# Embedding lookups, pairwise dot products and a three-layer top network

A Trainium2 kernel in raw Bass, and a series of changes to it. Each change is traced through the code, then its result is given.

The kernel handles 2048 samples in eight chunks of 256, and SP, ACT, DVE and PE each walk the same list `PLAN` of steps in their own queues, while Pool runs its own loop of gathers. Sixteen fields are gathered by Pool and transposed on PE (T), ten small tables are looked up by one-hot matmuls (O), and ACT copies both into a ring of three `et` tiles. PE forms dot products per sample (G), ACT copies them to `gram`, and DMAs (D) rearrange them into `zt_raw`. The split into high and low parts (Z) feeds the first layer (K, with X for the dense input), which is followed by the second (M) and the third (Y). Counting semaphores such as `g_copied`, `z_in`, `zt_split`, `h1_sums` and `et_copied` order the engines, and in chunk 0, `spare`, `raw` and `gram` first serve as staging for the tables, and `spare` and `raw` also for weights.

## The inputs

The reference program's inputs, by name, type and shape:

~~~text
r_dense_features: float32 [2048, 128]
ids: int32 [2048, 26]
tbl_0: float32 [12500, 128]
tbl_1: float32 [1000, 128]
tbl_2: float32 [1250, 128]
tbl_3: float32 [1000, 128]
tbl_4: float32 [1000, 128]
tbl_5: float32 [1000, 128]
tbl_6: float32 [1000, 128]
tbl_7: float32 [12500, 128]
tbl_8: float32 [12500, 128]
tbl_9: float32 [125000, 128]
tbl_10: float32 [1000, 128]
tbl_11: float32 [1250, 128]
tbl_12: float32 [1000, 128]
tbl_13: float32 [12500, 128]
tbl_14: float32 [1000, 128]
tbl_15: float32 [1250, 128]
tbl_16: float32 [1000, 128]
tbl_17: float32 [1000, 128]
tbl_18: float32 [12500, 128]
tbl_19: float32 [12500, 128]
tbl_20: float32 [1000, 128]
tbl_21: float32 [12500, 128]
tbl_22: float32 [12500, 128]
tbl_23: float32 [1000, 128]
tbl_24: float32 [1250, 128]
tbl_25: float32 [1000, 128]
W_top1: float32 [607, 512]
b_top1: float32 [512]
W_top2: float32 [512, 256]
b_top2: float32 [256]
W_top3: float32 [256, 1]
~~~

## The kernel

This version passes the check below.

~~~python
from contextlib import ExitStack
from itertools import accumulate
import concourse.bass as bass
from concourse import mybir
B, F, D = 2048, 26, 128
H1, H2 = 512, 256
NPAIR = F * (F - 1) // 2
ONE_HOT = (1, 3, 4, 5, 6, 10, 12, 14, 16, 17)
ROWS = 1000
GATHERED = tuple(f for f in range(F) if f not in ONE_HOT)
NO, NG = len(ONE_HOT), len(GATHERED)
COLUMNS = GATHERED + ONE_HOT
CH = 256
NCH = B // CH
TILES = CH // 128
GROUPS = CH // 4
FW = F + 1
KT = 8
KP = ROWS // KT
SPLIT = KP // 16 * 16
TILE_W = 128 * FW
ET_TILES = 3
PHASE = [(step[0], int(step[1:])) for step in (
    "T0 O5 Y0 G4 G5 O6 G6 G7 T1 O7 D0 D1 D2 O8 T2 X0 D3 D4 D5 D6 D7 D8 O9 T3 Z0 K0 O0 T4 G0 G1 O1 G2 G3 Z1 T5 O2 K1 "
    "T6 Z2 O3 K2 T7 O4 M0").split()]
AHEAD = 5
LAST_SP, LAST_ACT, LAST_POOL = (0, 1), (2,), (3,)
G_STEPS = 8
def later(kind, n):
    if kind == "O" and n < AHEAD:
        return 1
    if kind in "Y":
        return -2
    return -1 if kind in "DZXKMY" or kind == "G" and n >= G_STEPS // 2 else 0
PLAN = [(kind, p + later(kind, n), n) for p in range(-1, NCH + 2) for kind, n in PHASE
        if 0 <= p + later(kind, n) < NCH]
SIZES = (4, 4, 4, 4)
FIELD_AT = list(accumulate(SIZES, initial=0))
TR_TABLES = max(SIZES)
TR_HALF = len(SIZES)
TR_SLOTS = TILES * TR_HALF
PAIRS = (NO + 1) // 2
G_BANKS = 4
G_GROUPS = GROUPS // G_BANKS
ID_RING = 2
OH_RING = 12
ROW_RING = 6
STAGES = 5
def ends_pair(n):
    return n % 2 == 1 or n == NO - 1
STARTED = [x for x in PLAN if x[0] == "T" or x[0] == "O" and x[2] % 2 == 0]
SLOT = {x: i for i, x in enumerate(STARTED)}
EMPTIED = {(kind, c, n - n % 2 if kind == "O" else n): i for i, (kind, c, n) in enumerate(
    x for x in PLAN if x[0] == "T" or x[0] == "O" and ends_pair(x[2]))}
BLOCKS = ((6, 4, 0, 0), (14, 4, 0, 80), (10, 4, 1, 0), (0, 2, 1, 64), (22, 2, 1, 116), (24, 2, 1, 124),
          (2, 2, 2, 0), (4, 2, 2, 48), (18, 4, 2, 92))
KZ = 3
ZW = KZ * 128
W_READY = 1 + 2 * (KZ + 2)
BIAS_ROW = ZW - 1
QUARTERS = 4
ET_BANKS = 4
LANDED = [16 * QUARTERS * sum(block[2] == part for block in BLOCKS) for part in range(KZ)]
def z_inputs():
    rows = [-1] * ZW
    for i0, n, part, at in BLOCKS:
        for j in range(i0 + 1, FW):
            for i in range(i0, i0 + n):
                r = part * 128 + at + (j - i0 - 1) * n + i - i0
                if j == F:
                    rows[r] = D + COLUMNS[i]
                elif j > i:
                    a, b = sorted((COLUMNS[i], COLUMNS[j]))
                    rows[r] = D + F + a * (F - 1) - a * (a - 1) // 2 + b - a - 1
    return rows
def rows_use(c, n):
    i = c * TR_SLOTS + n
    landed = sum(16 * SIZES[j % TR_HALF] for j in range(i % ROW_RING, i + 1, ROW_RING))
    return i % ROW_RING, landed
def wait(eng, sem, value):
    if value > 0:
        eng.wait_ge(sem, value)
def dlrm_tower(nc, dense_t, ids_gather, ids_one_hot, tables, w1_dense, w1_z, w2, b2, w3, out):
    f32, f32r, i32 = mybir.dt.float32, mybir.dt.float32r, mybir.dt.int32
    ALU, ACT = mybir.AluOpType, mybir.ActivationFunctionType
    ctx = ExitStack()
    with ctx:
        def sb(name, shape, dt=f32):
            return ctx.enter_context(nc.sbuf_tensor(name, shape, dt))
        def banks(name, n):
            return [ctx.enter_context(nc.psum_tensor(f"{name}{i}", [128, 512], f32)) for i in range(n)]
        def sem(name):
            return ctx.enter_context(nc.semaphore(name))
        ident = sb("ident", [128, 128])
        first_row = sb("first_row", [128, 1])
        table_hi = sb("table_hi", [128, NO, KT, D], f32r)
        table_lo = sb("table_lo", [128, NO, KT, D], f32r)
        idx = sb("idx", [128, NCH * TILES * NG], i32)
        rows = sb("rows", [128, ROW_RING, TR_TABLES, D])
        idb = sb("idb", [128, ID_RING, 2, CH], i32)
        one_hot = sb("one_hot", [128, OH_RING, CH], f32r)
        xt = [sb(f"xt{i}", [128, CH]) for i in range(2)]
        et = sb("et", [128, ET_TILES * TILE_W])
        gram = sb("gram", [128, GROUPS * F])
        zt_raw = sb("zt_raw", [128, KZ, CH])
        x_parts = [sb(f"x_{part}", [128, CH], f32r) for part in ("hi", "lo")]
        zt_parts = [sb(f"zt_{part}", [128, KZ, CH], f32r) for part in ("hi", "lo")]
        h1_parts = [sb(f"h1_{part}", [128, H1 // 128, CH], f32r) for part in ("hi", "lo")]
        h2 = sb("h2", [128, H2 // 128, CH])
        y = h2[0:1, 0, :]
        spare = et[:, (ET_TILES - 1) * TILE_W:]
        raw = sb("raw", [128, 1024])
        W = KT * D
        staging = [spare[:, i * W:(i + 1) * W] for i in range(3)] + \
            [raw[:, i * W:(i + 1) * W] for i in range(STAGES - 4)] + [gram[:, 0:W]]
        table = [staging[n % STAGES].rearrange("p (k d) -> p k d", k=KT) for n in range(NO)]
        flat_h2, flat_z = [t[:, :, :].rearrange("p a b -> p (a b)") for t in (h2, zt_raw)]
        w1_raw = [flat_h2, flat_z[:, 0:H1], raw[:, 0:H1], spare[:, W:W + H1]]
        w1_again = raw[:, H1:2 * H1]
        w2_raw = spare[:, 0:W]
        w1_parts = [sb(f"w1_{part}", [128, 1 + KZ, H1], f32r) for part in ("hi", "lo")]
        w2_parts = [sb(f"w2_{part}", [128, H1 // 128, H2], f32r) for part in ("hi", "lo")]
        w3s = sb("w3s", [128, H2 // 128])
        b2s = sb("b2s", [128, H2 // 128])
        et_ps = banks("et_ps", ET_BANKS)
        g_ps = banks("g_ps", 2)
        m_ps = banks("m_ps", 2)
        idx_in = [sem(f"idx_in{i}") for i in range(2)]
        idb_in = [sem(f"idb_in{i}") for i in range(ID_RING)]
        table_in = [sem(f"table_in{n}") for n in range(NO)]
        xt_in = [sem(f"xt_in{i}") for i in range(2)]
        w_in = [sem(f"w_in{i}") for i in range(KZ + 3)]
        consts = sem("consts")
        table_hi_done = sem("table_hi_done")
        table_lo_done = sem("table_lo_done")
        w_ready = sem("w_ready")
        one_set = sem("one_set")
        z_in = [sem(f"z_in{n}") for n in range(KZ)]
        z_in_late = [sem(f"z_in_late{n}") for n in range(KZ)]
        g_cleared = sem("g_cleared")
        rows_in = [sem(f"rows_in{j}") for j in range(ROW_RING)]
        oh_ready = sem("oh_ready")
        oh_used = sem("oh_used")
        t_done = sem("t_done")
        et_copied = sem("et_copied")
        xt_copied = sem("xt_copied")
        g_done = sem("g_done")
        g_copied = sem("g_copied")
        zt_hi_done = sem("zt_hi_done")
        zt_split = sem("zt_split")
        x_hi_done = sem("x_hi_done")
        x_split = sem("x_split")
        h1_sums = sem("h1_sums")
        h1_hi_done = sem("h1_hi_done")
        h1_split = sem("h1_split")
        h2_sums = sem("h2_sums")
        h2_done = sem("h2_done")
        y_sums = sem("y_sums")
        y_copied = sem("y_copied")
        y_out = sem("y_out")
        waits_apart = sem("waits_apart")
        block = ctx.enter_context(nc.Block())
        def apart(eng):
            eng.sem_inc(waits_apart, 1)
        def et_tile(tile):
            return et[:, tile % ET_TILES * TILE_W:(tile % ET_TILES + 1) * TILE_W]
        def et_fields(tile, f, n):
            return et_tile(tile).rearrange("d (b f) -> d f b", f=FW)[:, f:f + n, :]
        def move_block(eng, c, n, quarters, landed=z_in):
            i0, width, part, at = BLOCKS[n]
            for q in quarters:
                src = gram[32 * q + i0 + 1:32 * q + FW, i0 * GROUPS:(i0 + width) * GROUPS]
                dst = zt_raw[at:at + width * (F - i0), part, q * GROUPS:(q + 1) * GROUPS]
                eng.dma_start(dst, src.rearrange("j (i g) -> j i g", i=width)).then_inc(landed[part], 16)
        def await_gram(eng, c):
            eng.wait_ge(g_copied, (c + 1) * G_BANKS)
            eng.wait_ge(one_set, 1)
            wait(eng, zt_split, c * KZ)
        @block.sync
        def _(sp):
            def load_ids(pair):
                c, i = divmod(pair, PAIRS)
                before, half = divmod(pair - ID_RING, PAIRS)
                wait(sp, oh_ready, (before * NO + min(2 * half + 2, NO)) * KT)
                n = min(2, NO - 2 * i)
                src = ids_one_hot[c:c + 1, 2 * i:2 * i + n, :]
                sp.dma_start(idb[:, pair % ID_RING, 0:n, :], src.broadcast_to([128, n, CH]))\
                    .then_inc(idb_in[pair % ID_RING], 16)
            def load_dense(c):
                wait(sp, xt_copied, c - 1)
                wait(sp, x_split, c - 1)
                sp.dma_start(xt[c % 2][:, :], dense_t[:, c * CH:(c + 1) * CH]).then_inc(xt_in[c % 2], 16)
            first = TILES * NG
            sp.dma_start(idx[:, 0:first], ids_gather[:, 0:first]).then_inc(idx_in[0], 16)
            load_ids(0)
            for n, f in enumerate(ONE_HOT):
                if n >= STAGES:
                    sp.wait_ge(table_lo_done, n - STAGES + 1)
                src = tables[f].rearrange("(p k) d -> p k d", k=KT)
                sp.dma_start(table[n][0:SPLIT], src[0:SPLIT]).then_inc(table_in[n], 16)
                sp.dma_start(table[n][SPLIT:KP], src[SPLIT:KP]).then_inc(table_in[n], 16)
                if n == 1:
                    load_ids(1)
                if n == 4:
                    load_dense(0)
                if n in (5, 7, NO - 1):
                    load_ids({5: 2, 7: 3}.get(n, PAIRS - 1))
            loaded = PAIRS
            sp.dma_start(idx[:, first:], ids_gather[:, first:]).then_inc(idx_in[1], 16)
            load_dense(1)
            sp.wait_ge(table_lo_done, 9)
            sp.dma_start(w1_raw[0], w1_dense[0:D, :]).then_inc(w_in[0], 16)
            sp.dma_start(w1_again, w1_dense[D:, :]).then_inc(w_in[0], 16)
            for k in range(KZ):
                sp.dma_start(w1_raw[1 + k], w1_z[k * 128:(k + 1) * 128, :]).then_inc(w_in[1 + k], 16)
            sp.dma_start(w2_raw.rearrange("p (k n) -> p k n", n=H2), w2.rearrange("(k p) n -> p k n", p=128))\
                .then_inc(w_in[KZ + 1], 16)
            sp.dma_start(b2s[:, :], b2).then_inc(w_in[KZ + 2], 16)
            sp.dma_start(w3s[:, :], w3).then_inc(w_in[KZ + 2], 16)
            for kind, c, n in PLAN:
                if kind == "O" and ends_pair(n):
                    pair = c * PAIRS + n // 2 + ID_RING
                    if loaded <= pair < NCH * PAIRS:
                        load_ids(pair)
                        if pair % PAIRS == 0 and pair // PAIRS >= 2:
                            load_dense(pair // PAIRS)
                if kind == "D":
                    if n == 0:
                        await_gram(sp, c)
                    move_block(sp, c, n, range(QUARTERS) if c < NCH - 1 else LAST_SP)
        @block.gpsimd
        def _(pool):
            nc.gpsimd.memset(ident[:, :], 0.0).then_inc(consts, 1)
            nc.gpsimd.iota(first_row[:, :], [[0, 1]], base=0, channel_multiplier=KT,
                           allow_small_or_imprecise_dtypes=True).then_inc(consts, 1)
            pool.wait_ge(consts, 2)
            nc.gpsimd.affine_select(out=ident[:, :], in_=ident[:, :], compare_op=ALU.not_equal, fill=1.0,
                                    base=0, pattern=[[-1, 128]], channel_multiplier=1).then_inc(consts, 1)
            pool.wait_ge(idx_in[0], 16)
            for i in range(NCH * TR_SLOTS):
                if i == TR_SLOTS:
                    pool.wait_ge(idx_in[1], 16)
                wait(pool, t_done, i - ROW_RING + 1)
                apart(pool)
                tile, j = divmod(i, TR_HALF)
                for n in range(SIZES[j]):
                    k = FIELD_AT[j] + n
                    nc.gpsimd.indirect_dma_start(
                        out=rows[:, i % ROW_RING, n, :], out_offset=None, in_=tables[GATHERED[k]],
                        in_offset=bass.IndirectOffsetOnAxis(idx[:, tile * NG + k:tile * NG + k + 1], 0))\
                        .then_inc(rows_in[i % ROW_RING], 16)
            if LAST_POOL:
                await_gram(pool, NCH - 1)
                for n in range(len(BLOCKS)):
                    move_block(pool, NCH - 1, n, LAST_POOL, z_in_late)
        @block.scalar
        def _(act):
            def table_hi_part(n):
                act.wait_ge(table_in[n], 32)
                nc.scalar.copy(table_hi[0:KP, n], table[n][0:KP]).then_inc(table_hi_done, 1)
            for n in range(STAGES):
                table_hi_part(n)
            for kind, c, n in PLAN:
                if kind == "O" and n == 0:
                    wait(act, g_done, (c - 1) * G_BANKS + G_BANKS // 2)
                    if c == 1:
                        act.wait_ge(table_lo_done, NO)
                        act.wait_ge(w_ready, W_READY)
                    act.wait_ge(xt_in[c % 2], (c // 2 + 1) * 16)
                    for t in range(TILES):
                        last = nc.scalar.copy(et_fields(TILES * c + t, F, 1)[:, 0, :].rearrange("d (q g) -> d q g", q=4),
                                              xt[c % 2][:, :].rearrange("d (q t g) -> d t q g", q=4, t=TILES)[:, t])
                    last.then_inc(xt_copied, 1)
                if kind == "O" and ends_pair(n):
                    act.wait_ge(oh_used, (c * NO + n + 1) * KT)
                    held = n % 2 + 1
                    src = et_ps[SLOT["O", c, n - n % 2] % ET_BANKS][:, 0:held * CH]\
                        .rearrange("d (f t b) -> d t f b", f=held, t=TILES)
                    for t in range(TILES):
                        last = nc.scalar.copy(et_fields(TILES * c + t, NG + n - n % 2, held), src[:, t])
                    last.then_inc(et_copied, 1)
                if kind == "O" and c == 0 and n + STAGES < NO:
                    table_hi_part(n + STAGES)
                if kind == "T":
                    act.wait_ge(t_done, c * TR_SLOTS + n + 1)
                    tile, j = divmod(c * TR_SLOTS + n, TR_HALF)
                    src = et_ps[SLOT["T", c, n] % ET_BANKS][:, 0:SIZES[j] * 128]
                    nc.scalar.copy(et_fields(tile, FIELD_AT[j], SIZES[j]),
                                   src.rearrange("d (f b) -> d f b", f=SIZES[j])).then_inc(et_copied, 1)
                if kind == "G" and n % 2 == 1:
                    bank = n // 2
                    act.wait_ge(g_done, c * G_BANKS + bank + 1)
                    if c == 0 and n == 1:
                        act.wait_ge(table_lo_done, NO)
                    if c > 0 and n == 1:
                        for part in range(KZ):
                            act.wait_ge(z_in[part], c * LANDED[part])
                    dst = gram[:, :].rearrange("p (f g) -> p g f", f=F)[:, bank * G_GROUPS:(bank + 1) * G_GROUPS, :]
                    src = g_ps[bank % 2][:, 0:G_GROUPS * F].rearrange("p (g f) -> p g f", f=F)
                    nc.scalar.copy(dst, src).then_inc(g_copied, 1)
                if kind == "D" and c == NCH - 1 and LAST_ACT:
                    if n == 0:
                        await_gram(act, c)
                    move_block(act, c, n, LAST_ACT)
                if kind == "Z":
                    if c == NCH - 1 and LAST_POOL:
                        late = LANDED[n] * len(LAST_POOL) // QUARTERS
                        act.wait_ge(z_in_late[n], late)
                        act.wait_ge(z_in[n], (c + 1) * LANDED[n] - late)
                    else:
                        act.wait_ge(z_in[n], (c + 1) * LANDED[n])
                    if c == 0:
                        act.wait_ge(w_ready, W_READY)
                    wait(act, h1_sums, 2 * c)
                    nc.scalar.copy(zt_parts[0][:, n, :], zt_raw[:, n, :]).then_inc(zt_hi_done, 1)
                if kind == "K" and n == KZ - 1:
                    if c == 0:
                        act.wait_ge(w_ready, W_READY)
                        act.wait_ge(w_in[KZ + 2], 32)
                    wait(act, h2_sums, c)
                    for half in range(2):
                        act.wait_ge(h1_sums, 2 * c + half + 1)
                        nc.scalar.activation(h1_parts[0][:, 2 * half:2 * half + 2, :],
                                             m_ps[half][:, :].rearrange("p (m b) -> p m b", m=2), ACT.Relu)\
                            .then_inc(h1_hi_done, 1)
                if kind == "M":
                    act.wait_ge(h2_sums, c + 1)
                    wait(act, y_out, c * 16)
                    for m in range(2):
                        last = nc.scalar.activation(h2[:, m, :], m_ps[0][:, m * CH:(m + 1) * CH], ACT.Relu,
                                                    bias=b2s[:, m:m + 1])
                    last.then_inc(h2_done, 1)
                if kind == "Y":
                    act.wait_ge(y_sums, c + 1)
                    nc.scalar.copy(y, m_ps[1][0:1, 0:CH]).then_inc(y_copied, 1)
                    act.wait_ge(y_copied, c + 1)
                    act.dma_start(out[:, c * CH:(c + 1) * CH], y).then_inc(y_out, 16)
            act.wait_ge(y_out, NCH * 16)
        @block.vector
        def _(dve):
            for bank in g_ps:
                nc.vector.memset(bank[:, 0:G_GROUPS * F], 0.0).then_inc(g_cleared, 1)
            def split_parts(parts, src, hi_done, count, done):
                hi, lo = parts
                nc.vector.tensor_copy(hi, src).then_inc(hi_done, 1)
                dve.wait_ge(hi_done, count)
                nc.vector.tensor_tensor(lo, src, hi.bitcast(f32), ALU.subtract).then_inc(done, 1)
            def table_lo_part(n):
                dve.wait_ge(table_hi_done, n + 1)
                nc.vector.tensor_tensor(table_lo[0:KP, n], table[n][0:KP], table_hi[0:KP, n].bitcast(f32),
                                        ALU.subtract).then_inc(table_lo_done, 1)
            def build(unit):
                c, n = divmod(unit, NO)
                pair = c * PAIRS + n // 2
                if n % 2 == 0:
                    dve.wait_ge(idb_in[pair % ID_RING], (pair // ID_RING + 1) * 16)
                for k in range(KT):
                    at = unit * KT + k
                    wait(dve, oh_used, at - OH_RING + 1)
                    nc.vector.tensor_scalar(one_hot[0:KP, at % OH_RING, :], idb[0:KP, pair % ID_RING, n % 2, :],
                                            first_row[0:KP, 0:1], float(k), ALU.subtract, ALU.is_equal)\
                        .then_inc(oh_ready, 1)
                if unit + 1 < NO:
                    table_lo_part(unit + 1)
            def split_weights(k):
                if k == 0:
                    dve.wait_ge(w_in[0], 32)
                    nc.vector.tensor_tensor(w1_raw[0], w1_raw[0], w1_again, ALU.add).then_inc(w_ready, 1)
                    dve.wait_ge(w_ready, 1)
                else:
                    dve.wait_ge(w_in[k], 16)
                if k <= KZ:
                    split_parts([t[:, k, :] for t in w1_parts], w1_raw[k], w_ready, 2 * k + 2, w_ready)
                else:
                    split_parts([t[:, :, :] for t in w2_parts], w2_raw.rearrange("p (k n) -> p k n", n=H2),
                                w_ready, 2 * k + 2, w_ready)
            nc.vector.memset(zt_raw[96:128, KZ - 1, :], 1.0).then_inc(one_set, 1)
            dve.wait_ge(consts, 3)
            table_lo_part(0)
            build(0)
            for kind, c, n in PLAN:
                if kind == "O" and c * NO + n + 1 < NCH * NO:
                    build(c * NO + n + 1)
                if kind == "G" and c == 0 and n < 4:
                    for k in ((0, 1), (2,), (3,), (4,))[n]:
                        split_weights(k)
                if kind == "G" and n == 7:
                    wait(dve, h1_sums, 2 * c)
                    dve.wait_ge(xt_in[c % 2], (c // 2 + 1) * 16)
                    split_parts([t[:, :] for t in x_parts], xt[c % 2][:, :], x_hi_done, c + 1, x_split)
                if kind == "Z":
                    dve.wait_ge(zt_hi_done, c * KZ + n + 1)
                    nc.vector.tensor_tensor(zt_parts[1][:, n, :], zt_raw[:, n, :], zt_parts[0][:, n, :].bitcast(f32),
                                            ALU.subtract).then_inc(zt_split, 1)
                if kind == "K" and n == KZ - 1:
                    for half in range(2):
                        dve.wait_ge(h1_hi_done, 2 * c + half + 1)
                        hi, lo = [t[:, 2 * half:2 * half + 2, :] for t in h1_parts]
                        nc.vector.scalar_tensor_tensor(lo, m_ps[half][:, :].rearrange("p (m b) -> p m b", m=2), 0.0,
                                                       hi.bitcast(f32), ALU.max, ALU.subtract).then_inc(h1_split, 1)
        @block.tensor
        def _(pe):
            pe.wait_ge(consts, 3)
            def first_layer(c, k):
                for m in range(4):
                    for a, b in ((0, 0), (1, 0), (0, 1)):
                        rhs = zt_parts[b][:, k - 1, :] if k else x_parts[b][:, :]
                        last = nc.tensor.matmul(m_ps[m // 2][:, m % 2 * CH:(m % 2 + 1) * CH],
                                                w1_parts[a][:, k, m * 128:(m + 1) * 128], rhs,
                                                start=k == m % 2 == 0 and (a, b) == (0, 0),
                                                stop=k == KZ and m % 2 == 1 and (a, b) == (0, 1))
                    if k == KZ and m % 2 == 1:
                        last.then_inc(h1_sums, 1)
            for kind, c, n in PLAN:
                if (kind == "T" or kind == "O" and n % 2 == 0) and SLOT[kind, c, n] >= ET_BANKS:
                    pe.wait_ge(et_copied, EMPTIED[STARTED[SLOT[kind, c, n] - ET_BANKS]] + 1)
                if kind == "T":
                    place, landed = rows_use(c, n)
                    ps = et_ps[SLOT["T", c, n] % ET_BANKS]
                    pe.wait_ge(rows_in[place], landed)
                    for k in range(SIZES[n % TR_HALF]):
                        last = nc.tensor.transpose(ps[:, k * 128:(k + 1) * 128], rows[:, place, k, :], ident[:, :])
                    last.then_inc(t_done, 1)
                if kind == "O":
                    ps = et_ps[SLOT["O", c, n - n % 2] % ET_BANKS]
                    for k in range(KT):
                        at = (c * NO + n) * KT + k
                        pe.wait_ge(oh_ready, at + 1)
                        for part in (table_hi, table_lo):
                            last = nc.tensor.matmul(ps[:, n % 2 * CH:(n % 2 + 1) * CH], part[0:KP, n, k, :],
                                                    one_hot[0:KP, at % OH_RING, :], start=k == 0 and part is table_hi,
                                                    stop=k == KT - 1 and part is table_lo)
                        last.then_inc(oh_used, 1)
                if kind == "G":
                    bank = n // 2
                    if c == 0 and n == 0:
                        pe.wait_ge(g_cleared, 2)
                    if n % (G_STEPS // 2) == 0:
                        slot = (n // (G_STEPS // 2) + 1) * TR_HALF - 1
                        pe.wait_ge(et_copied, max(EMPTIED["T", c, slot], EMPTIED["O", c, (NO - 1) // 2 * 2]) + 1)
                        pe.wait_ge(xt_copied, c + 1)
                    if n % 2 == 0:
                        wait(pe, g_copied, c * G_BANKS + bank - 1)
                    e = et_tile(TILES * c + n // (G_STEPS // 2))
                    for i in range(GROUPS // G_STEPS):
                        grp = n * GROUPS // G_STEPS + i
                        for q in range(4):
                            at, col = (32 * q + grp % 32) * FW, grp % G_GROUPS * F
                            last = nc.tensor.matmul(g_ps[bank % 2][32 * q:32 * q + FW, col:col + F], e[:, at:at + FW],
                                                    e[:, at:at + F], start=True, stop=True)
                    if n % 2 == 1:
                        last.then_inc(g_done, 1)
                if kind == "X":
                    if c == 0:
                        pe.wait_ge(w_ready, W_READY)
                    pe.wait_ge(x_split, c + 1)
                    wait(pe, h1_split, 2 * c)
                    wait(pe, y_copied, c)
                    first_layer(c, 0)
                if kind == "K":
                    pe.wait_ge(zt_split, c * KZ + n + 1)
                    first_layer(c, n + 1)
                if kind == "M":
                    for m in range(2):
                        for k in range(4):
                            if m == 0 and k == 0:
                                pe.wait_ge(h1_split, 2 * c + 1)
                            if m == 0 and k == 2:
                                pe.wait_ge(h1_split, 2 * c + 2)
                            for a, b in ((0, 0), (1, 0), (0, 1)):
                                last = nc.tensor.matmul(m_ps[0][:, m * CH:(m + 1) * CH],
                                                        w2_parts[a][:, k, m * 128:(m + 1) * 128],
                                                        h1_parts[b][:, k, :],
                                                        start=k == 0 and (a, b) == (0, 0),
                                                        stop=k == 3 and (a, b) == (0, 1))
                    last.then_inc(h2_sums, 1)
                if kind == "Y":
                    pe.wait_ge(h2_done, c + 1)
                    for k in range(H2 // 128):
                        last = nc.tensor.matmul(m_ps[1][0:1, 0:CH], w3s[:, k:k + 1], h2[:, k, :],
                                                start=k == 0, stop=k == H2 // 128 - 1)
                    last.then_inc(y_sums, 1)
def kernel(**inputs):
    import numpy as np
    import concourse.bacc as bacc
    from concourse.bass_utils import run_bass_kernel_spmd
    nc = bacc.Bacc("TRN2", target_bir_lowering=False, num_devices=1)
    arrays = {}
    def give(name, a):
        a = np.ascontiguousarray(a)
        arrays[name] = a
        return nc.dram_tensor(name, a.shape, mybir.dt.from_np(a.dtype), kind="ExternalInput").ap()
    ids = np.asarray(inputs["ids"])
    gather = ids[:, list(GATHERED)].reshape(NCH, QUARTERS, TILES, 32, NG).transpose(1, 3, 0, 2, 4)\
        .reshape(128, NCH * TILES * NG)
    one_hot = ids[:, list(ONE_HOT)].reshape(NCH, QUARTERS, TILES, 32, NO).transpose(0, 4, 2, 1, 3).reshape(NCH, NO, CH)
    w1 = np.asarray(inputs["W_top1"])
    z_rows = np.array(z_inputs())
    w1_z = np.zeros((ZW, H1), w1.dtype)
    w1_z[z_rows >= 0] = w1[z_rows[z_rows >= 0]]
    w1_z[BIAS_ROW] = np.asarray(inputs["b_top1"])
    args = [
        give("dense_t", np.asarray(inputs["r_dense_features"]).T),
        give("ids_gather", gather),
        give("ids_one_hot", one_hot),
        [give(f"tbl_{f}_in", np.asarray(inputs[f"tbl_{f}"])) for f in range(F)],
        give("w1_dense", np.concatenate([w1[:D], w1[D + F + NPAIR:]])),
        give("w1_z", w1_z),
        give("w2", np.asarray(inputs["W_top2"])),
        give("b2", np.asarray(inputs["b_top2"]).reshape(H2 // 128, 128).T),
        give("w3", np.asarray(inputs["W_top3"]).reshape(H2 // 128, 128).T),
    ]
    out = nc.dram_tensor("out", (1, B), mybir.dt.float32, kind="ExternalOutput").ap()
    dlrm_tower(nc, *args, out)
    r = run_bass_kernel_spmd(nc, [arrays], core_ids=[0])
    return r.results[0]["out"].reshape(B, 1)
~~~

## The check

Each version is built for the chip and then run in the instruction-level simulator with its race detector on. The run must end, and the outputs must be finite and agree with the reference within bounds. A version can fail by a data race (a PSUM bank conflict among them), a semaphore race, a deadlock, NaN or inf, wrong values, a read of memory that it has not written, or a refusal by the build. The simulator fills memory that was never written with NaN and refuses most reads of bytes that still belong to an earlier tile.

## Change 1, to the kernel above

~~~diff
--- before.py
+++ after.py
@@ -21,16 +21,14 @@
 TILE_W = 128 * FW
 ET_TILES = 3
 PHASE = [(step[0], int(step[1:])) for step in (
-    "T0 O5 Y0 G4 G5 O6 G6 G7 T1 O7 D0 D1 D2 O8 T2 X0 D3 D4 D5 D6 D7 D8 O9 T3 Z0 K0 O0 T4 G0 G1 O1 G2 G3 Z1 T5 O2 K1 "
-    "T6 Z2 O3 K2 T7 O4 M0").split()]
+    "T0 O5 G4 G5 O6 G6 G7 T1 X0 O7 D0 D1 O8 T2 Z0 D2 K0 O9 T3 D3 D4 D5 Z1 K1 G0 G1 T4 D6 O0 G2 G3 D7 O1 T5 D8 "
+    "O2 Z2 T6 K2 O3 T7 O4 M0 Y0").split()]
 AHEAD = 5
 LAST_SP, LAST_ACT, LAST_POOL = (0, 1), (2,), (3,)
 G_STEPS = 8
 def later(kind, n):
     if kind == "O" and n < AHEAD:
         return 1
-    if kind in "Y":
-        return -2
     return -1 if kind in "DZXKMY" or kind == "G" and n >= G_STEPS // 2 else 0
 PLAN = [(kind, p + later(kind, n), n) for p in range(-1, NCH + 2) for kind, n in PHASE
         if 0 <= p + later(kind, n) < NCH]
~~~

The change reorders PHASE, spreading the D steps among the X, Z, K, G and O steps, and runs Y0 right after M0 in the same phase instead of a phase later. Two things are to be checked: whether SP can issue D6, D7 and D8 while ACT waits on z_in at G1, and whether m_ps[1] and h2 are free of earlier users when Y0 takes them.

At G1 of chunk c ACT executes `act.wait_ge(z_in[part], c * LANDED[part])`, which needs D6 to D8 of chunk c-1, all behind G1 in `PLAN`. On SP, D6 and D7 carry no wait, since `await_gram` is called only for n = 0. Before D8 stands `load_ids` at O1, which wants `oh_ready` at ((c+1)*10+2)*8. DVE builds that second unit at its O0 and needs four of the eight `oh_used` increments from PE's O0. PE's O0 takes the bank of O8, four starts earlier, T4 takes T1's, G0 waits for the copies of T3 and O9, and K1 in front of it needs Z1's. ACT makes all of these copies before G1, so SP reaches D8 while ACT waits.

K2 fills `m_ps[1]`. PE's M waits for `h1_split` at 2c+2, which DVE raises after ACT's second Relu through `h1_hi_done`, so both reads precede Y. Y waits for `h2_done`, ACT writes `y` after `y_sums`, the next M waits for `y_out`, and the next X for `y_copied`. Every reuse is ordered.

Verdict: it passes the check.

Result: the version passed the check.

## Change 2, on top of change 1

~~~diff
--- before.py
+++ after.py
@@ -21,8 +21,8 @@
 TILE_W = 128 * FW
 ET_TILES = 3
 PHASE = [(step[0], int(step[1:])) for step in (
-    "T0 O5 G4 G5 O6 G6 G7 T1 X0 O7 D0 D1 O8 T2 Z0 D2 K0 O9 T3 D3 D4 D5 Z1 K1 G0 G1 T4 D6 O0 G2 G3 D7 O1 T5 D8 "
-    "O2 Z2 T6 K2 O3 T7 O4 M0 Y0").split()]
+    "T0 O5 G4 G5 O6 G6 G7 T1 X0 O7 D0 D1 D2 O8 T2 D3 D4 D5 D6 D7 D8 O9 T3 Z0 K0 G0 G1 T4 O0 Z1 G2 G3 K1 O1 T5 "
+    "O2 T6 Z2 O3 K2 T7 O4 M0 Y0").split()]
 AHEAD = 5
 LAST_SP, LAST_ACT, LAST_POOL = (0, 1), (2,), (3,)
 G_STEPS = 8
@@ -44,6 +44,7 @@
 OH_RING = 12
 ROW_RING = 6
 STAGES = 5
+GRAMS = 1
 def ends_pair(n):
     return n % 2 == 1 or n == NO - 1
 STARTED = [x for x in PLAN if x[0] == "T" or x[0] == "O" and x[2] % 2 == 0]
~~~

The change reorders PHASE so that all D steps precede Z0 and G0 to G3 fall among O0, Z1 and K1, and it defines the constant GRAMS. Two things are to be checked: whether PE can finish G3 without any step that ACT makes only after its g_done wait at O0, and whether all D reads of gram have landed before ACT overwrites it at G1.

At O0 of chunk c ACT executes `wait(act, g_done, (c - 1) * G_BANKS + G_BANKS // 2)`, so it needs G3 of chunk c-1, which stands behind O0. PE's steps up to there are K0, G0, G1, T4, O0, G2, G3. K0 needs Z0. G0 needs the copies of T3 and O9. T4 takes T1's bank and O0 takes O8's, emptied at O9. G2 needs `g_copied` at (c-1)*4, reached at the preceding G7. ACT makes all of these before O0. K1, which needs Z1, comes after G3. For c = 1 ACT also wants `w_ready` at 11, and DVE adds the last of it at G2 and G3 without ACT. PE finishes G3.

Each chunk makes 8, 16 and 12 moves into the three parts, so `LANDED` is 128, 256 and 192. ACT's G1 of chunk c waits for c times these. The moves of chunk c wait for `g_copied` at (c+1)*4, so none can pad the sum. The Trainium skill's page "DMA: Bandwidth & Descriptors" says that the full 16 means landed data; the full total therefore covers every read of `gram`.

Verdict: it passes the check.

Result: the version passed the check.

## Change 3, to the kernel above

~~~diff
--- before.py
+++ after.py
@@ -20,20 +20,27 @@
 SPLIT = KP // 16 * 16
 TILE_W = 128 * FW
 ET_TILES = 3
-PHASE = [(step[0], int(step[1:])) for step in (
+PHASE = (
     "T0 O5 Y0 G4 G5 O6 G6 G7 T1 O7 D0 D1 D2 O8 T2 X0 D3 D4 D5 D6 D7 D8 O9 T3 Z0 K0 O0 T4 G0 G1 O1 G2 G3 Z1 T5 O2 K1 "
-    "T6 Z2 O3 K2 T7 O4 M0").split()]
+    "T6 Z2 O3 K2 T7 O4 M0").split()
+LAST = (
+    "T0 O5 Y0 G4 G5 O6 G6 G7 T1 O7 D0 D1 D2 O8 T2 X0 D3 D4 D5 D6 D7 D8 O9 T3 Z0 K0 T4 G0 G1 G2 G3 Z1 T5 K1 "
+    "Z2 K2 T6 M0 y0 T7").split()
+TAIL = (
+    "G4 G5 G6 G7 D0 D1 D2 D3 D4 D5 D6 D7 D8 X0 Z0 K0 Z1 K1 Z2 K2 M0 y0").split()
 AHEAD = 5
-LAST_SP, LAST_ACT, LAST_POOL = (0, 1), (2,), (3,)
+MOVES = ("SSSS",) * 9
+LAST_MOVES = ("SSAA", "SSAP", "SSAA", "SSAP", "SSAA", "SSAP", "SSAA", "SSAP", "SSAA")
 G_STEPS = 8
 def later(kind, n):
     if kind == "O" and n < AHEAD:
         return 1
     if kind in "Y":
         return -2
-    return -1 if kind in "DZXKMY" or kind == "G" and n >= G_STEPS // 2 else 0
-PLAN = [(kind, p + later(kind, n), n) for p in range(-1, NCH + 2) for kind, n in PHASE
-        if 0 <= p + later(kind, n) < NCH]
+    return -1 if kind in "DZXKMYy" or kind == "G" and n >= G_STEPS // 2 else 0
+PLAN = [(step[0].upper(), p + later(step[0], int(step[1:])), int(step[1:])) for p in range(-1, NCH + 1)
+        for step in (PHASE if p < NCH - 1 else LAST if p < NCH else TAIL)
+        if 0 <= p + later(step[0], int(step[1:])) < NCH]
 SIZES = (4, 4, 4, 4)
 FIELD_AT = list(accumulate(SIZES, initial=0))
 TR_TABLES = max(SIZES)
@@ -172,6 +179,10 @@
                 src = gram[32 * q + i0 + 1:32 * q + FW, i0 * GROUPS:(i0 + width) * GROUPS]
                 dst = zt_raw[at:at + width * (F - i0), part, q * GROUPS:(q + 1) * GROUPS]
                 eng.dma_start(dst, src.rearrange("j (i g) -> j i g", i=width)).then_inc(landed[part], 16)
+        def quarters_of(engine, c, n):
+            return [q for q in range(QUARTERS) if (MOVES if c < NCH - 1 else LAST_MOVES)[n][q] == engine]
+        def landed_late(part):
+            return sum(16 * len(quarters_of("P", NCH - 1, n)) for n, block in enumerate(BLOCKS) if block[2] == part)
         def await_gram(eng, c):
             eng.wait_ge(g_copied, (c + 1) * G_BANKS)
             eng.wait_ge(one_set, 1)
@@ -227,7 +238,7 @@
                 if kind == "D":
                     if n == 0:
                         await_gram(sp, c)
-                    move_block(sp, c, n, range(QUARTERS) if c < NCH - 1 else LAST_SP)
+                    move_block(sp, c, n, quarters_of("S", c, n))
         @block.gpsimd
         def _(pool):
             nc.gpsimd.memset(ident[:, :], 0.0).then_inc(consts, 1)
@@ -249,10 +260,9 @@
                         out=rows[:, i % ROW_RING, n, :], out_offset=None, in_=tables[GATHERED[k]],
                         in_offset=bass.IndirectOffsetOnAxis(idx[:, tile * NG + k:tile * NG + k + 1], 0))\
                         .then_inc(rows_in[i % ROW_RING], 16)
-            if LAST_POOL:
-                await_gram(pool, NCH - 1)
-                for n in range(len(BLOCKS)):
-                    move_block(pool, NCH - 1, n, LAST_POOL, z_in_late)
+            await_gram(pool, NCH - 1)
+            for n in range(len(BLOCKS)):
+                move_block(pool, NCH - 1, n, quarters_of("P", NCH - 1, n), z_in_late)
         @block.scalar
         def _(act):
             def table_hi_part(n):
@@ -298,17 +308,14 @@
                     dst = gram[:, :].rearrange("p (f g) -> p g f", f=F)[:, bank * G_GROUPS:(bank + 1) * G_GROUPS, :]
                     src = g_ps[bank % 2][:, 0:G_GROUPS * F].rearrange("p (g f) -> p g f", f=F)
                     nc.scalar.copy(dst, src).then_inc(g_copied, 1)
-                if kind == "D" and c == NCH - 1 and LAST_ACT:
+                if kind == "D":
                     if n == 0:
                         await_gram(act, c)
-                    move_block(act, c, n, LAST_ACT)
+                    move_block(act, c, n, quarters_of("A", c, n))
                 if kind == "Z":
-                    if c == NCH - 1 and LAST_POOL:
-                        late = LANDED[n] * len(LAST_POOL) // QUARTERS
-                        act.wait_ge(z_in_late[n], late)
-                        act.wait_ge(z_in[n], (c + 1) * LANDED[n] - late)
-                    else:
-                        act.wait_ge(z_in[n], (c + 1) * LANDED[n])
+                    late = landed_late(n) if c == NCH - 1 else 0
+                    wait(act, z_in_late[n], late)
+                    act.wait_ge(z_in[n], (c + 1) * LANDED[n] - late)
                     if c == 0:
                         act.wait_ge(w_ready, W_READY)
                     wait(act, h1_sums, 2 * c)
~~~

The change gives the last two phases their own step lists, LAST and TAIL, and deals the quarters of each block to SP, ACT and Pool by MOVES and LAST_MOVES. Two things are to be checked: whether PLAN holds every step of every chunk exactly once in a workable order, and whether the z_in and z_in_late waits at Z match the moves issued on each engine.

`PLAN` uses PHASE for p = -1 to 6, LAST for 7 and TAIL for 8. O0 to O4 run one chunk ahead, so PHASE yields them for chunks 0 to 7 and LAST omits them. LAST holds T, O5 to O9 and G0 to G3 of chunk 7, with G4 to G7, D, X, Z, K and M of chunk 6; TAIL holds the latter for chunk 7. `Y0` is offset by -2 and `y0` by -1: PHASE gives chunks 0 to 4, LAST gives 5 and 6, TAIL gives 7. X of chunk 6 waits for `y_copied` at 6, after `Y0` in LAST; X of chunk 7 waits for 7, after `y0`. Every step occurs once, and X of chunks 6 and 7 stands behind the Y that it needs. ACT's `await_gram`, now run at D0 of every chunk, needs its own G7 and the previous chunk's Z2, both ahead of D0.

For the last chunk Pool moves one quarter of blocks 1, 3, 5 and 7, so `landed_late` is 16, 32 and 16. SP and ACT make 7, 14 and 11 moves, adding 112, 224 and 176 to `z_in`. These equal 128-16, 256-32 and 192-16, what Z expects. In earlier chunks SP makes all four quarters and `late` is 0. The waits match the moves.

Verdict: it passes the check.

Result: the version passed the check.

## Change 4, on top of change 3

~~~diff
--- before.py
+++ after.py
@@ -21,21 +21,21 @@
 TILE_W = 128 * FW
 ET_TILES = 3
 PHASE = (
-    "T0 O5 Y0 G4 G5 O6 G6 G7 T1 O7 D0 D1 D2 O8 T2 X0 D3 D4 D5 D6 D7 D8 O9 T3 Z0 K0 O0 T4 G0 G1 O1 G2 G3 Z1 T5 O2 K1 "
-    "T6 Z2 O3 K2 T7 O4 M0").split()
+    "O5 G4 G5 G6 G7 T0 O6 D0 D1 D2 D3 X0 O7 T1 D4 D5 D6 O8 Z0 D7 D8 K0 T2 O9 Z1 T3 K1 Z2 G0 G1 O0 G2 G3 "
+    "K2 T4 O1 T5 M0 O2 Y0 O3 T6 O4 T7").split()
 LAST = (
-    "T0 O5 Y0 G4 G5 O6 G6 G7 T1 O7 D0 D1 D2 O8 T2 X0 D3 D4 D5 D6 D7 D8 O9 T3 Z0 K0 T4 G0 G1 G2 G3 Z1 T5 K1 "
-    "Z2 K2 T6 M0 y0 T7").split()
+    "O5 G4 G5 G6 G7 T0 O6 D0 D1 D2 D3 X0 O7 T1 D4 D5 D6 O8 Z0 D7 D8 K0 T2 O9 Z1 T3 K1 Z2 G0 G1 G2 G3 K2 "
+    "T4 M0 T5 Y0 T6 T7").split()
 TAIL = (
-    "G4 G5 G6 G7 D0 D1 D2 D3 D4 D5 D6 D7 D8 X0 Z0 K0 Z1 K1 Z2 K2 M0 y0").split()
+    "G4 G5 G6 G7 D0 D1 D2 D3 D4 D5 D6 D7 D8 X0 Z0 K0 Z1 K1 Z2 K2 M0 Y0").split()
 AHEAD = 5
-MOVES = ("SSSS",) * 9
+MOVES = ("SSAA",) * 9
 LAST_MOVES = ("SSAA", "SSAP", "SSAA", "SSAP", "SSAA", "SSAP", "SSAA", "SSAP", "SSAA")
 G_STEPS = 8
 def later(kind, n):
     if kind == "O" and n < AHEAD:
         return 1
-    if kind in "Y":
+    if kind in "":
         return -2
     return -1 if kind in "DZXKMYy" or kind == "G" and n >= G_STEPS // 2 else 0
 PLAN = [(step[0].upper(), p + later(step[0], int(step[1:])), int(step[1:])) for p in range(-1, NCH + 1)
@@ -53,6 +53,7 @@
 OH_RING = 12
 ROW_RING = 6
 STAGES = 5
+GRAMS = 1
 def ends_pair(n):
     return n % 2 == 1 or n == NO - 1
 STARTED = [x for x in PLAN if x[0] == "T" or x[0] == "O" and x[2] % 2 == 0]
@@ -108,7 +109,7 @@
         one_hot = sb("one_hot", [128, OH_RING, CH], f32r)
         xt = [sb(f"xt{i}", [128, CH]) for i in range(2)]
         et = sb("et", [128, ET_TILES * TILE_W])
-        gram = sb("gram", [128, GROUPS * F])
+        gram = [sb(f"gram{i}", [128, GROUPS * F]) for i in range(GRAMS)]
         zt_raw = sb("zt_raw", [128, KZ, CH])
         x_parts = [sb(f"x_{part}", [128, CH], f32r) for part in ("hi", "lo")]
         zt_parts = [sb(f"zt_{part}", [128, KZ, CH], f32r) for part in ("hi", "lo")]
@@ -117,9 +118,9 @@
         y = h2[0:1, 0, :]
         spare = et[:, (ET_TILES - 1) * TILE_W:]
         raw = sb("raw", [128, 1024])
+        late = gram[GRAMS - 1]
         W = KT * D
-        staging = [spare[:, i * W:(i + 1) * W] for i in range(3)] + \
-            [raw[:, i * W:(i + 1) * W] for i in range(STAGES - 4)] + [gram[:, 0:W]]
+        staging = [spare[:, i * W:(i + 1) * W] for i in range(3)] + [raw[:, 0:W], gram[0][:, 0:W]]
         table = [staging[n % STAGES].rearrange("p (k d) -> p k d", k=KT) for n in range(NO)]
         flat_h2, flat_z = [t[:, :, :].rearrange("p a b -> p (a b)") for t in (h2, zt_raw)]
         w1_raw = [flat_h2, flat_z[:, 0:H1], raw[:, 0:H1], spare[:, W:W + H1]]
@@ -176,7 +177,7 @@
         def move_block(eng, c, n, quarters, landed=z_in):
             i0, width, part, at = BLOCKS[n]
             for q in quarters:
-                src = gram[32 * q + i0 + 1:32 * q + FW, i0 * GROUPS:(i0 + width) * GROUPS]
+                src = gram[c % GRAMS][32 * q + i0 + 1:32 * q + FW, i0 * GROUPS:(i0 + width) * GROUPS]
                 dst = zt_raw[at:at + width * (F - i0), part, q * GROUPS:(q + 1) * GROUPS]
                 eng.dma_start(dst, src.rearrange("j (i g) -> j i g", i=width)).then_inc(landed[part], 16)
         def quarters_of(engine, c, n):
@@ -300,12 +301,12 @@
                 if kind == "G" and n % 2 == 1:
                     bank = n // 2
                     act.wait_ge(g_done, c * G_BANKS + bank + 1)
-                    if c == 0 and n == 1:
+                    if c < GRAMS and n == 1:
                         act.wait_ge(table_lo_done, NO)
-                    if c > 0 and n == 1:
+                    if c >= GRAMS and n == 1:
                         for part in range(KZ):
-                            act.wait_ge(z_in[part], c * LANDED[part])
-                    dst = gram[:, :].rearrange("p (f g) -> p g f", f=F)[:, bank * G_GROUPS:(bank + 1) * G_GROUPS, :]
+                            act.wait_ge(z_in[part], (c - GRAMS + 1) * LANDED[part])
+                    dst = gram[c % GRAMS][:, :].rearrange("p (f g) -> p g f", f=F)[:, bank * G_GROUPS:(bank + 1) * G_GROUPS, :]
                     src = g_ps[bank % 2][:, 0:G_GROUPS * F].rearrange("p (g f) -> p g f", f=F)
                     nc.scalar.copy(dst, src).then_inc(g_copied, 1)
                 if kind == "D":
~~~

The change reorders PHASE and LAST, runs Y0 one phase earlier, splits the moves of every chunk but the last between SP and ACT, and makes gram a list of GRAMS buffers. Two things are to be checked: whether ACT's waits in await_gram and at O0 are met by steps not queued behind them, and whether the z_in wait at G1 covers all reads of the gram buffer being overwritten.

At D0 of chunk p-1 ACT's `await_gram` wants `g_copied` at 4p, which its own G7 three steps earlier completes, and `zt_split` from Z2 of chunk p-2, a phase earlier. At O0 of chunk p+1 it wants `g_done` at 4p+2, hence G3 of chunk p, behind O0 in the list. PE reaches G3 through K1, G0, G1, O0 and G2. K1 needs Z1, G0 needs the copies of T3 and O9, O0 takes T1's bank, and G2 needs G7's copy. ACT makes all of them before O0, and K2, which needs Z2, follows G3. At c = 1 the weight splits that `w_ready` counts run on DVE, up to its G3, with no ACT step behind O0. Both waits are met.

With `GRAMS` at 1, `gram[c % GRAMS]` is always `gram[0]`, and G1 waits for (c - 1 + 1) * `LANDED[part]`. Two quarters from SP and two from ACT give 64 per block, so 128, 256 and 192 per chunk. Moves of chunk c need `g_copied` at (c+1)*4, which ACT adds after this copy. The total is reached only when every earlier read has landed.

Verdict: it passes the check.

Result: the version passed the check.

## Change 5, on top of change 1

~~~diff
--- before.py
+++ after.py
@@ -109,8 +109,8 @@
         spare = et[:, (ET_TILES - 1) * TILE_W:]
         raw = sb("raw", [128, 1024])
         W = KT * D
-        staging = [spare[:, i * W:(i + 1) * W] for i in range(3)] + \
-            [raw[:, i * W:(i + 1) * W] for i in range(STAGES - 4)] + [gram[:, 0:W]]
+        staging = [spare[:, 0:W], spare[:, W:2 * W], spare[:, 2 * W:3 * W], gram[:, 0:W]] + \
+            [raw[:, i * W:(i + 1) * W] for i in range(STAGES - 4)]
         table = [staging[n % STAGES].rearrange("p (k d) -> p k d", k=KT) for n in range(NO)]
         flat_h2, flat_z = [t[:, :, :].rearrange("p a b -> p (a b)") for t in (h2, zt_raw)]
         w1_raw = [flat_h2, flat_z[:, 0:H1], raw[:, 0:H1], spare[:, W:W + H1]]
~~~

The change swaps the last two entries of staging, so that gram becomes the fourth staging buffer for the tables and raw the fifth. Two things are to be checked: whether the last table staged in raw has been split before SP loads w1_again and w1_raw[2] there, and whether the last table staged in gram has been split before ACT's first copy into gram.

`table[n]` is `staging[n % STAGES]` with `STAGES` at 5. The list now reads three slices of `spare`, then `gram`, then `raw`, so `raw` holds tables 4 and 9. Before the weights SP executes `sp.wait_ge(table_lo_done, 9)`. DVE's ninth increment is `table_lo_part(8)`, at the end of `build(7)`. DVE then runs the eight `tensor_scalar` steps of `build(8)`, and only after them `table_lo_part(9)`, which subtracts `table_hi` from table 9 in `raw`. On the ninth increment SP is free to load `w1_again`, which is `raw[:, H1:2 * H1]`, columns 512 to 1023 of the area holding table 9. No wait orders that write behind DVE's read of table 9, so the weights can replace the table values first. `w1_raw[2]` hits the other half of `raw` in the same way, but is issued later.

`gram` now holds tables 3 and 8. ACT's first copy into it, at G1 of chunk 0, waits for `table_lo_done` at `NO`, which is 10, past both tables. That place holds; the load into `raw` is a race.

Verdict: it fails with a data race.

Result: the version failed with a data race.

~~~text
RaceCondition: Single-core race (core 0)
WRITE(raw) without proper synchronization with prior op READ(raw) which is DVE instruction #85, but this WRITE is only synchronized with DVE instructions through #76. The current op is SDMA packets on HWDGE queue of SP (qSPDynamicHW) engines 0,1,2,3,4,5,6,7,8,9,10,11,12,13,14,15 (#30 on engine 0).
Prior Instruction I-2134 : DVE TensorTensor wait:S[table_hi_done]>=10 out=[dt.float32r@table_lo_set+9216:[[10240, 125], [1, 1024]]] in=[dt.float32@raw_set:[[1024, 125], [1, 1024]], dt.float32@table_hi_set+9216:[[10240, 125], [1, 1024]]] op=AluOpType.subtract  update:S[table_lo_done]++1
[cut]
~~~

## Change 6, on top of change 1

~~~diff
--- before.py
+++ after.py
@@ -206,7 +206,7 @@
             loaded = PAIRS
             sp.dma_start(idx[:, first:], ids_gather[:, first:]).then_inc(idx_in[1], 16)
             load_dense(1)
-            sp.wait_ge(table_lo_done, 9)
+            sp.wait_ge(table_lo_done, 7)
             sp.dma_start(w1_raw[0], w1_dense[0:D, :]).then_inc(w_in[0], 16)
             sp.dma_start(w1_again, w1_dense[D:, :]).then_inc(w_in[0], 16)
             for k in range(KZ):
~~~

The change lowers from 9 to 7 the value of table_lo_done for which SP waits before it loads the weights into their staging areas. Two things are to be checked: whether every table staged in raw has had its last read before w1_again and w1_raw[2] are loaded there, and whether the same holds in spare for w1_raw[3] and w2_raw.

With `STAGES` at 5, `staging[3]` is `raw`, all 1024 columns of it, and it holds tables 3 and 8. ACT reads table 8 in `table_hi_part(8)`, issued at its O3 of chunk 0, and DVE reads it in `table_lo_part(8)`, which adds the ninth count of `table_lo_done`. SP now continues at 7. The seventh count is `table_lo_part(6)`, and that subtraction waited for `table_hi_done` at 7, so the wait covers ACT's copies of tables 0 to 6 only. The copy of table 8 is two further on and nothing else on SP's path waits for it. SP then loads `w1_again`, columns 512 to 1023 of `raw`, with ACT's read of table 8 unordered against the write. DVE's read of it is unordered too, as is the later load of `w1_raw[2]`.

In `spare`, `w1_raw[3]` lies in `staging[1]`, which held tables 1 and 6, and `w2_raw` in `staging[0]`, which held tables 0 and 5. Seven counts cover tables 0 to 6, so those two loads are ordered. The load into `raw` is a race.

Verdict: it fails with a data race.

Result: the version failed with a data race.

~~~text
RaceCondition: Single-core race (core 0)
WRITE(raw) without proper synchronization with prior op READ(raw) which is Activation instruction #15, but this WRITE is only synchronized with Activation instructions through #11. The current op is SDMA packets on HWDGE queue of SP (qSPDynamicHW) engines 0,1,2,3,4,5,6,7,8,9,10,11,12,13,14,15 (#30 on engine 0).
Prior Instruction I-1419 : ACT TensorCopy wait:S[table_in8]>=32 out=[dt.float32r@table_hi_set+8192:[[10240, 125], [1, 1024]]] in=[dt.float32@raw_set:[[1024, 125], [1, 1024]]]  update:S[table_hi_done]++1
Current Instruction I-91 :  SP DMACopy out=[dt.float32@raw_set+512:[[1024, 128], [1, 512]]] in=[dt.float32@w1_dense_set+65536:[[512, 128], [1, 512]]] queue=qSPDynamicHW mode=Copy oob_is_err=True cce_op=AluOpType.bypass single_packet=False ant_dge_precooked=True  update:S[w_in0]+=16
~~~
